# A change to a kernel

A Trainium2 kernel in Tile. Each change is traced through the code before it is run; then its result is given, and at the end why.

## The inputs

From the reference program:

~~~python
kernel_name = 'mk_sandwich_d1_jaxref_r4_4a7449'
_drawn_inputs = setup_inputs
def setup_inputs(seed: int=0):
    np.random.seed(seed)
    _w = jnp.asarray
    def _L0_attn_setup():
        import jax, jax.numpy as jnp
        import numpy as np
        import math
        HIDDEN = 512
        NUM_HEADS = 16
        HEAD_SIZE = HIDDEN // NUM_HEADS
        BATCH = 2
        SEQ = 512
        key = jax.random.key(seed)
        k_x, k_wq, k_bq, k_wo, k_bo = jax.random.split(key, 5)
        scale_in = 1.0 / math.sqrt(HIDDEN)
        return {'x': jax.random.normal(k_x, (BATCH, SEQ, HIDDEN), dtype=jnp.float32), 'Wqkv': jax.random.normal(k_wq, (HIDDEN, 3 * HIDDEN), dtype=jnp.float32) * scale_in, 'bqkv': jax.random.normal(k_bq, (3 * HIDDEN,), dtype=jnp.float32) * 0.01, 'Wo': jax.random.normal(k_wo, (HIDDEN, HIDDEN), dtype=jnp.float32) * scale_in, 'bo': jax.random.normal(k_bo, (HIDDEN,), dtype=jnp.float32) * 0.01}
    _L0_attn_in = _L0_attn_setup()
    def _L0_ffn_setup():
        import jax, jax.numpy as jnp
        import numpy as np
        ZERO_POINT = 128.0
        def _dequant(wq, scale):
            return (wq.astype(jnp.float32) - ZERO_POINT) * scale[:, None]
        key = jax.random.key(seed)
        ks = jax.random.split(key, 7)
        H, I = (512, 2048)
        B, S = (2, 512)
        hidden_state = jax.random.normal(ks[0], (B, S, H), dtype=jnp.float32)
        gate_w = jax.random.randint(ks[1], (I, H), 0, 64, dtype=jnp.int32)
        up_w = jax.random.randint(ks[2], (I, H), 0, 64, dtype=jnp.int32)
        down_w = jax.random.randint(ks[3], (H, I), 0, 64, dtype=jnp.int32)
        gate_scale = jax.random.uniform(ks[4], (I,), dtype=jnp.float32) * 0.02
        up_scale = jax.random.uniform(ks[5], (I,), dtype=jnp.float32) * 0.02
        down_scale = jax.random.uniform(ks[6], (H,), dtype=jnp.float32) * 0.02
        return {'hidden_state': hidden_state, 'gate_w': gate_w, 'gate_scale': gate_scale, 'up_w': up_w, 'up_scale': up_scale, 'down_w': down_w, 'down_scale': down_scale}
    _L0_ffn_in = _L0_ffn_setup()
    _d = {'L0_attn_x': _L0_attn_in['x'], 'L0_attn_Wqkv': _L0_attn_in['Wqkv'], 'L0_attn_bqkv': _L0_attn_in['bqkv'], 'L0_attn_Wo': _L0_attn_in['Wo'], 'L0_attn_bo': _L0_attn_in['bo'], 'L0_ffn_gate_w': _L0_ffn_in['gate_w'], 'L0_ffn_gate_scale': _L0_ffn_in['gate_scale'], 'L0_ffn_up_w': _L0_ffn_in['up_w'], 'L0_ffn_up_scale': _L0_ffn_in['up_scale'], 'L0_ffn_down_w': _L0_ffn_in['down_w'], 'L0_ffn_down_scale': _L0_ffn_in['down_scale']}
    _x0 = _d['L0_attn_x']
    _d['L0_attn_x'] = jax.random.normal(jax.random.fold_in(jax.random.key(seed), 1), (4, 1024, 512), dtype=_x0.dtype)
    del _x0
    return _d
def setup_inputs(seed=0):
    import zlib
    import numpy as np
    out = dict(_drawn_inputs(seed))
    spreads = {}
    factors = {}
    for name, (base, spread) in spreads.items():
        noise = np.random.default_rng([zlib.crc32(name.encode()), seed]).standard_normal(out[name].shape)
        drawn = base * np.exp(spread * noise) if base else spread * noise
        out[name] = jnp.asarray(drawn.astype(out[name].dtype))
    for name, factor in factors.items():
        out[name] = (out[name] * factor).astype(out[name].dtype)
    return out
~~~

## The kernel

This version passes the check below.

~~~python
import math
from contextlib import ExitStack
import concourse.bass as bass
import concourse.tile as tile
from concourse import mybir
from concourse.bass import ts
from concourse.masks import make_identity
from concourse._compat import with_exitstack
F32 = mybir.dt.float32
F32R = mybir.dt.float32r
BF16 = mybir.dt.bfloat16
I32 = mybir.dt.int32
AF = mybir.ActivationFunctionType
ALU = mybir.AluOpType
AX = mybir.AxisListType
P = 128
MASKED = -10000.0
ZERO_POINT = 128.0
EPS = 1e-5
EXACT = 4096.0 - ZERO_POINT
@with_exitstack
def tile_attn_ffn_sandwich(
    ctx: ExitStack,
    tc: tile.TileContext,
    x: bass.AP,
    wqkv: bass.AP,
    bqkv: bass.AP,
    wo: bass.AP,
    bo: bass.AP,
    gate_wt: bass.AP,
    gate_s: bass.AP,
    up_wt: bass.AP,
    up_s: bass.AP,
    down_wt: bass.AP,
    down_s: bass.AP,
    out: bass.AP,
):
    nc = tc.nc
    B, S, H = x.shape
    I = gate_wt.shape[1]
    HC = H // P
    D = 32
    HPB = P // D
    NJ = S // P
    NT = B * NJ
    IC = I // P
    GT = 4
    RSQ = 1.0 / math.sqrt(D)
    IB = 256
    pre = {}
    keep = ctx.enter_context(tc.tile_pool(name="keep", bufs=1))
    dram = ctx.enter_context(
        tc.tile_pool(name="between", bufs=1, space=bass.MemoryType.DRAM)
    )
    x2 = dram.tile([B, S, H], F32, tag="x2", name="x2")
    ident = keep.tile([P, P], F32, tag="ident", name="ident")
    make_identity(nc, ident)
    minus_half = keep.tile([P, 1], F32, tag="minus_half", name="minus_half")
    nc.gpsimd.memset(minus_half, -0.5)
    def mean_rstd(pool, tiles, name):
        n = len(tiles)
        mv = pool.tile([P, n, 2], F32, tag="mv", name=f"mv_{name}")
        for i, t in enumerate(tiles):
            st = pool.tile([P, 6], F32, tag="st", name=f"st_{name}_{i}")
            nc.vector.bn_stats(st, t)
            nc.vector.bn_aggr(mv[:, i, :], st)
        rs = pool.tile([P, n], F32, tag="rs", name=f"rs_{name}")
        nc.gpsimd.tensor_scalar_add(rs, mv[:, :, 1], EPS)
        nc.gpsimd.tensor_tensor(
            mv[:, :, 1], rs, minus_half.to_broadcast((P, n)), ALU.pow
        )
        return mv
    def normalized(dst, src, mv, i):
        nc.vector.tensor_scalar(
            dst, src, mv[:, i, 0:1], mv[:, i, 1:2], ALU.subtract, ALU.mult
        )
    with ExitStack() as actx:
        pctx = actx.enter_context(ExitStack())
        wproj = pctx.enter_context(tc.tile_pool(name="a_proj", bufs=1))
        pxn = pctx.enter_context(tc.tile_pool(name="a_xn", bufs=2))
        def right(name, bufs):
            return actx.enter_context(tc.tile_pool(name=name, bufs=bufs, side="right"))
        e1, e2, e3, p4 = right("a_e1", 1), right("a_e2", 2), right("a_e3", 3), right("a_4", 4)
        cpool = right("a_w", 1)
        p1, p2, p3 = right("a_1", 1), right("a_2", 2), right("a_3", 3)
        ppt = right("a_pt", 5)
        ps_st = actx.enter_context(
            tc.tile_pool(name="a_st", bufs=1, space=bass.MemoryType.PSUM)
        )
        ps_big = actx.enter_context(
            tc.tile_pool(name="a_big", bufs=2, space=bass.MemoryType.PSUM)
        )
        ps_acc = actx.enter_context(
            tc.tile_pool(name="a_acc", bufs=1, space=bass.MemoryType.PSUM)
        )
        wsrc = wqkv.rearrange("(c p) n -> p c n", p=P)
        w_in = {}
        def load_w(hb, parts):
            for which in parts:
                t = wproj.tile([P, HC, P], F32, tag=f"w{which}{hb}", name=f"w{which}{hb}")
                o = which * H + hb * P
                nc.scalar.dma_start(t, wsrc[:, :, o : o + P])
                w_in[which, hb] = t
        wo_sb = cpool.tile([P, HC, H], F32, tag="wo", name="wo_sb")
        b_sb = cpool.tile([P, 3 * HC], F32, tag="b_in", name="b_sb")
        bo_sb = e1.tile([P, H], F32, tag="bo", name="bo_sb")
        nc.scalar.dma_start(b_sb, bqkv)
        load_w(0, range(2))
        rest = [lambda: load_w(0, [2])]
        for hb in range(1, HC):
            rest += [lambda hb=hb, k=k: load_w(hb, [k]) for k in range(3)]
        rest += [
            lambda: nc.scalar.dma_start(wo_sb, wo.rearrange("(c p) n -> p c n", p=P)),
            lambda: nc.scalar.dma_start(bo_sb, bo.to_broadcast((P, H))),
        ]
        bq_sb = cpool.tile([P, HC], F32, tag="bq", name="bq_sb")
        nc.vector.tensor_scalar_mul(bq_sb, b_sb[:, :HC], RSQ)
        ident_bf = cpool.tile([P, P], BF16, tag="ident_bf", name="ident_bf")
        nc.vector.tensor_copy(ident_bf, ident)
        bound = cpool.tile([P, P], F32, tag="bound", name="bound")
        nc.gpsimd.memset(bound, 3.0e38)
        nc.gpsimd.affine_select(
            out=bound, in_=bound, compare_op=ALU.is_ge, fill=MASKED, base=0,
            pattern=[[-1, P]], channel_multiplier=1,
        )
        zero = cpool.tile([P, 1], F32, tag="zero", name="zero")
        nc.gpsimd.memset(zero, 0.0)
        masked = cpool.tile([P, 1], F32, tag="masked", name="masked")
        nc.gpsimd.memset(masked, MASKED)
        ones = cpool.tile([P, D], F32, tag="ones", name="ones")
        nc.gpsimd.memset(ones, 1.0)
        ones_bf = cpool.tile([P, P], BF16, tag="ones_bf", name="ones_bf")
        nc.gpsimd.memset(ones_bf, 1.0)
        sel = cpool.tile([P, P], BF16, tag="sel", name="sel")
        nc.gpsimd.memset(sel, 0.0)
        for h in range(HPB):
            nc.gpsimd.memset(sel[h * D : h * D + 3, h * D : (h + 1) * D], 1.0)
        behind = e1.tile([P, S], F32, tag="behind", name="behind")
        nc.gpsimd.iota(
            behind, pattern=[[-1, S]], base=S - 1, channel_multiplier=0,
            allow_small_or_imprecise_dtypes=True,
        )
        least = [
            cpool.tile([P, 4, HPB], F32, tag=f"least{g}", name=f"least{g}")
            for g in range(S // 512)
        ]
        for g, t in enumerate(least):
            nc.gpsimd.memset(t, -MASKED)
        nc.gpsimd.affine_select(
            out=least[-1], in_=least[-1], compare_op=ALU.is_gt, fill=3.0e38,
            base=4 * P - 1, pattern=[[-P, 4], [0, HPB]], channel_multiplier=-1,
        )
        wide = [
            cpool.tile([P, 4, HPB, D], BF16, tag=f"wide{k}", name=f"wide{k}")
            for k in range(2)
        ]
        for t in wide:
            nc.gpsimd.memset(t, 0.0)
        blocks = [
            src[r * P : (r + 1) * P, k * 512 : (k + 1) * 512]
            for src in (gate_wt, up_wt, down_wt)
            for r in range(src.shape[0] // P)
            for k in range(src.shape[1] // 512)
        ]
        fits = keep.tile([1, 1], I32, tag="fits", name="fits")
        greatest = keep.tile([P, len(blocks)], F32, tag="greatest", name="greatest")
        actx.enter_context(
            tc.manual_schedule(
                engines={
                    mybir.EngineType.PE, mybir.EngineType.Activation,
                    mybir.EngineType.DVE, mybir.EngineType.Pool, mybir.EngineType.SP,
                }
            )
        )
        G = S // 512
        steps = [(b, hb, g) for b in range(B) for hb in range(HC) for g in range(G)]
        at = {}
        n_periods = 0
        for step in steps:
            at[step] = n_periods
            n_periods += 4 * (step[2] + 1)
        LEAD = 12
        state = {}
        later = []
        def by_columns(out, pairs):
            for c, (lhsT, rhs) in enumerate(pairs):
                for k in range(P // D):
                    nc.tensor.matmul(
                        out[k * D : (k + 1) * D, :],
                        lhsT=lhsT[:, k * D : (k + 1) * D],
                        rhs=rhs,
                        start=(c == 0),
                        stop=(c == len(pairs) - 1),
                    )
        def maxima(step, jj, k, halves, alone=False):
            b, hb, g = step
            if ("nm", step) not in state:
                state["nm", step] = e3.tile(
                    [P, 2, 4, HPB], F32, tag="nm", name=f"nm_{b}_{hb}_{g}"
                )
            nm = state["nm", step]
            qT, kT = state["q", b, hb], state["k", b, hb]
            j = 4 * g + jj
            n = min((j + 1) * P - 512 * k, 512)
            for u in halves:
                pool, tag = (ps_st, "st") if alone and u else (ps_big, "big")
                sc = pool.tile(
                    [P, 2, 512], F32, tag=tag,
                    name=f"sc_{b}_{hb}_{j}_{k}_{u}",
                )
                for h in (2 * u, 2 * u + 1):
                    nc.tensor.matmul(
                        sc[:, h % 2, :n],
                        lhsT=qT[h * D : (h + 1) * D, ts(j, P)],
                        rhs=kT[h * D : (h + 1) * D, 512 * k : 512 * k + n],
                        start=True,
                        stop=True,
                    )
                if k == g:
                    nc.vector.tensor_tensor(
                        sc[:, :, n - P : n], sc[:, :, n - P : n],
                        bound.unsqueeze(1).to_broadcast((P, 2, P)), ALU.min,
                    )
                nc.vector.tensor_reduce(
                    nm[:, k, jj, 2 * u : 2 * u + 2], sc[:, :, :n], AX.X, ALU.max, negate=True
                )
        def shift_parts(step):
            g = step[2]
            nm = state["nm", step]
            m = nm[:, 0]
            if g:
                nc.vector.tensor_tensor(m, m, nm[:, 1], ALU.min)
            nc.vector.tensor_tensor(m, m, least[g], ALU.min)
            w = wide[g % 2]
            nc.vector.tensor_copy(w[:, :, :, 0], m)
            nc.vector.tensor_tensor(m, m, w[:, :, :, 0], ALU.subtract)
            nc.vector.tensor_copy(w[:, :, :, 1], m)
            nc.vector.tensor_tensor(w[:, :, :, 2], m, w[:, :, :, 1], ALU.subtract)
        def shift_rows(step):
            b, hb, g = step
            w = wide[g % 2]
            pm = ps_big.tile([P, 4, P], BF16, tag="big", name=f"pm_{b}_{hb}_{g}")
            for jj in range(4):
                nc.tensor.transpose(
                    pm[:, jj, :], w[:, jj].rearrange("p h d -> p (h d)"), ident_bf
                )
            mT = p3.tile([P, 512], BF16, tag="mT", name=f"mT_{b}_{hb}_{g}")
            nc.scalar.copy(mT, pm.rearrange("p j n -> p (j n)"))
            state["mT", step] = mT
        def masked_part(step):
            b, hb, g = step
            mT, vl = state["mT", step], state["vl", b, hb]
            pb = ps_big.tile([P, 512], F32, tag="big", name=f"pb_{b}_{hb}_{g}")
            nc.tensor.matmul(pb, lhsT=sel, rhs=mT, start=True, stop=True)
            t1 = e2.tile([P, 512], F32, tag="t1", name=f"t1_{b}_{hb}_{g}")
            nc.scalar.activation(t1, pb, AF.Exp, bias=masked)
            t2 = e2.tile([P, 512], F32, tag="t2", name=f"t2_{b}_{hb}_{g}")
            def counts():
                if g == G - 1:
                    nc.gpsimd.memset(t1[:, 511:512], 0.0)
                nc.gpsimd.tensor_tensor(t2, behind[:, ts(g, 512)], t1, ALU.mult)
            def sums():
                nc.gpsimd.tensor_tensor(t1, t1, vl[:, 512 * g + 1 : 512 * g + 513], ALU.mult)
            later.extend((counts, sums))
            state["extra", step] = t1, t2
        def weights(step, c, halves):
            b, hb, g = step
            qT, kT, mT = state["q", b, hb], state["k", b, hb], state["mT", step]
            q0 = max(c * P, 512 * g)
            n = 512 * (g + 1) - q0
            st = {}
            for u in halves:
                pool, tag = (ps_big, "big") if u and len(halves) > 1 else (ps_st, "st")
                st[u] = pool.tile([P, 2, 512], F32, tag=tag, name=f"st_{b}_{hb}_{g}_{c}_{u}")
            heads = [h for u in halves for h in (2 * u, 2 * u + 1)]
            for h in heads:
                nc.tensor.matmul(
                    st[h // 2][:, h % 2, :n],
                    lhsT=ones_bf[h * D : h * D + 3, :],
                    rhs=mT[h * D : h * D + 3, 512 - n :],
                    start=True,
                    stop=False,
                )
            for h in heads:
                nc.tensor.matmul(
                    st[h // 2][:, h % 2, :n],
                    lhsT=kT[h * D : (h + 1) * D, ts(c, P)],
                    rhs=qT[h * D : (h + 1) * D, q0 : q0 + n],
                    start=False,
                    stop=True,
                )
            for u in halves:
                pT = ppt.tile([P, 2, 512], F32, tag="pT", name=f"pT_{b}_{hb}_{g}_{c}_{u}")
                nc.scalar.activation(pT[:, :, :n], st[u][:, :, :n], AF.Exp)
                if c >= 4 * g:
                    nc.gpsimd.affine_select(
                        out=pT[:, :, :P], in_=pT[:, :, :P], compare_op=ALU.is_ge, fill=0.0,
                        base=0, pattern=[[0, 2], [1, P]], channel_multiplier=-1,
                    )
                state["pT", step, c, u] = pT
        def values(step, c):
            b, hb, g = step
            v = state["vt", b, hb]
            n = 512 * (g + 1) - max(c * P, 512 * g)
            first, last = c == 0, c == 4 * g + 3
            if first:
                for t in ("po", "pd"):
                    state[t] = ps_acc.tile([P, 512], F32, tag=t, name=f"{t}_{b}_{hb}_{g}")
            pT = [state.pop(("pT", step, c, u)) for u in range(2)]
            for t in ("po", "pd"):
                for h in range(HPB):
                    nc.tensor.matmul(
                        state[t][h * D : (h + 1) * D, 512 - n :],
                        lhsT=v[:, c, h * D : (h + 1) * D] if t == "po" else ones,
                        rhs=pT[h // 2][:, h % 2, :n],
                        start=first,
                        stop=last,
                    )
        def finish(step):
            b, hb, g = step
            if g == 0:
                state["o", b, hb] = p2.tile(
                    [P, S], F32, tag=f"o{hb}", name=f"o_{b}_{hb}"
                )
            o = state["o", b, hb]
            t1, t2 = state.pop(("extra", step))
            nc.vector.tensor_tensor(t2, state["pd"], t2, ALU.add)
            nc.vector.tensor_tensor(t1, state["po"], t1, ALU.add)
            def divide(k):
                nc.vector.reciprocal(t2[:, ts(k, P)], t2[:, ts(k, P)])
                nc.gpsimd.tensor_tensor(
                    o[:, ts(4 * g + k, P)], t1[:, ts(k, P)], t2[:, ts(k, P)], ALU.mult
                )
            for k in range(4):
                later.append(lambda k=k: divide(k))
        def ln_load(b, j):
            xr = e3.tile([P, H], F32, tag="xr", name=f"xr_{b}_{j}")
            nc.sync.dma_start(xr, x[b, j * P : (j + 1) * P, :])
            state["xr", b, j] = xr
        def ln_stats(b, j):
            state["mv", b, j] = mean_rstd(p4, [state["xr", b, j]], f"a{b}_{j}")
        def ln_norm(b, j):
            xn = e2.tile([P, H], F32, tag="xn", name=f"xn_{b}_{j}")
            normalized(xn, state.pop(("xr", b, j)), state.pop(("mv", b, j)), 0)
            state["xn", b, j] = xn
        def ln_turn(b, j):
            if j == 0:
                state["xnT", b] = pxn.tile([P, HC, S], F32, tag="xnT", name=f"xnT_{b}")
            xn = state.pop(("xn", b, j))
            pt = ps_big.tile([P, HC, P], F32, tag="big", name=f"xt_{b}_{j}")
            for c in range(HC):
                nc.tensor.transpose(pt[:, c, :], xn[:, ts(c, P)], ident)
            nc.scalar.copy(state["xnT", b][:, :, ts(j, P)], pt)
        def project(b, hb, which, q):
            xnT = state["xnT", b]
            name = "qkv"[which], b, hb
            if name not in state:
                state[name] = (p3 if which < 2 else p1).tile(
                    [P, S], F32, tag=f"in{which}", name=f"in_{b}_{hb}_{which}"
                )
            pq = ps_big.tile([P, 256], F32, tag="big", name=f"pq_{b}_{hb}_{which}_{q}")
            by_columns(pq, [(w_in[which, hb][:, c, :], xnT[:, c, ts(q, 256)]) for c in range(HC)])
            t = state[name][:, ts(q, 256)]
            if which == 0:
                nc.scalar.activation(t, pq, AF.Identity, bias=bq_sb[:, hb : hb + 1], scale=RSQ)
            else:
                bias = b_sb[:, which * HC + hb : which * HC + hb + 1]
                nc.scalar.activation(t, pq, AF.Identity, bias=bias)
        def turn_v(b, hb, half):
            if half == 0:
                state["vt", b, hb] = p2.tile([P, NJ, P], F32, tag="vt", name=f"vt_{b}_{hb}")
            vT = state["v", b, hb]
            pv = ps_big.tile([P, 4, P], F32, tag="big", name=f"pv_{b}_{hb}_{half}")
            for i in range(4):
                nc.tensor.transpose(pv[:, i, :], vT[:, ts(4 * half + i, P)], ident)
            nc.vector.tensor_copy(state["vt", b, hb][:, 4 * half : 4 * half + 4, :], pv)
        def later_v(b, hb):
            vl = e2.tile([P, S + 1], F32, tag="vl", name=f"vl_{b}_{hb}")
            state["vl", b, hb] = vl
            nc.gpsimd.memset(vl[:, S : S + 1], 0.0)
            nc.vector.tensor_tensor_scan(
                vl[:, S - 1 :: -1], state.pop(("v", b, hb))[:, ::-1],
                zero.to_broadcast((P, S)), 0.0, ALU.add, ALU.add,
            )
        def project_out(b, j, half):
            if half == 0:
                xo = e2.tile([P, H], F32, tag="xo", name=f"xo_{b}_{j}")
                nc.sync.dma_start(xo, x[b, j * P : (j + 1) * P, :])
                state["y"] = e2.tile([P, H], F32, tag="y", name=f"y_{b}_{j}"), xo
            y, xo = state["y"]
            py = ps_big.tile([P, 256], F32, tag="big", name=f"py_{b}_{j}_{half}")
            by_columns(
                py, [(state["o", b, c][:, ts(j, P)], wo_sb[:, c, ts(half, 256)]) for c in range(HC)]
            )
            nc.vector.tensor_tensor(y[:, ts(half, 256)], py, bo_sb[:, ts(half, 256)], ALU.add)
            if half == 1:
                state["ymv", b, j] = mean_rstd(p4, [y], f"o{b}_{j}"), y, xo
        def store_out(b, j):
            mv, y, xo = state.pop(("ymv", b, j))
            normalized(y, y, mv, 0)
            nc.gpsimd.tensor_tensor(xo, xo, y, ALU.add)
            nc.sync.dma_start(x2[b, j * P : (j + 1) * P, :], xo)
        def look_load(n):
            if n < len(blocks):
                state["look", n] = e2.tile([P, 512], I32, tag="look", name=f"look_{n}")
                nc.sync.dma_start(state["look", n], blocks[n])
        def look(n):
            nc.vector.tensor_reduce(
                greatest[:, n : n + 1], state.pop(("look", n)), AX.X, ALU.max,
                apply_absolute_value=True,
            )
            look_load(n + 1)
        def ffn_begin():
            pctx.close()
            pool = ctx.enter_context(tc.tile_pool(name="pre", bufs=1))
            tiles = {
                "gs": [P, IC], "us": [P, IC], "ds": [P, H], "rows": [P, GT, H],
                "hi": [P, HC, GT * P], "lo": [P, HC, GT * P],
                "g": [P, HC, IB], "u": [P, HC, IB], "d": [P, IB // P, H],
            }
            for k, shape in tiles.items():
                dtype = F32 if k in ("gs", "us", "ds", "rows") else F32R
                pre[k] = pool.tile(shape, dtype, tag=f"pre_{k}", name=f"pre_{k}")
            raw = actx.enter_context(tc.tile_pool(name="a_raw", bufs=1))
            for i in range(GT):
                nc.sync.dma_start(pre["rows"][:, i, :], x2[0, i * P : (i + 1) * P, :])
            for k, src in (
                ("g", gate_wt.rearrange("(c p) i -> p c i", p=P)[:, :, :IB]),
                ("u", up_wt.rearrange("(c p) i -> p c i", p=P)[:, :, :IB]),
                ("d", down_wt.rearrange("(k p) h -> p k h", p=P)[:, : IB // P, :]),
            ):
                state["raw", k] = raw.tile(tiles[k], I32, tag=f"raw_{k}", name=f"raw_{k}")
                nc.sync.dma_start(state["raw", k], src)
            nc.sync.dma_start(pre["gs"], gate_s)
            nc.sync.dma_start(pre["us"], up_s)
            nc.sync.dma_start(pre["ds"], down_s.to_broadcast((P, H)))
        def ffn_stage(i):
            if i < GT:
                row = pre["rows"][:, i, :]
                xn = e2.tile([P, H], F32, tag="xn", name=f"xn2_{i}")
                normalized(xn, row, mean_rstd(p4, [row], f"f{i}"), 0)
                state["xn2", i] = xn
            if i > 0:
                xn = state.pop(("xn2", i - 1))
                pt = ps_big.tile([P, HC, P], F32, tag="big", name=f"xt2_{i - 1}")
                for c in range(HC):
                    nc.tensor.transpose(pt[:, c, :], xn[:, ts(c, P)], ident)
                hi, lo = (pre[k][:, :, ts(i - 1, P)] for k in ("hi", "lo"))
                nc.scalar.copy(hi, pt)
                nc.vector.tensor_tensor(lo, pt, hi, ALU.subtract)
            if i < 3:
                k = "gud"[i]
                nc.vector.tensor_scalar_add(pre[k], state.pop(("raw", k)), -ZERO_POINT)
        def check_weights():
            pf = ps_big.tile([P, P], F32, tag="big", name="pf")
            most = p4.tile([P, 1], F32, tag="most", name="most")
            nc.vector.tensor_reduce(most, greatest, AX.X, ALU.max)
            nc.tensor.transpose(pf[:1, :], most, ident)
            top = p4.tile([1, 1], F32, tag="top", name="top")
            nc.vector.tensor_reduce(top, pf[:1, :], AX.X, ALU.max)
            nc.vector.tensor_scalar(fits, top, EXACT, None, ALU.is_le)
        FULL = 1.75
        lanes = {k: [] for k in ("qk", "v", "out")}
        whole = {k: [] for k in ("rows", "ln", "turn")}
        emitted = {}
        def put(lane, cost, due, ready, f, *args):
            lane.append((cost, due, ready, f, args))
        def count(what):
            emitted[what] = emitted.get(what, 0) + 1
        def in_piece(b, hb, which, q):
            project(b, hb, which, q)
            count(("v" if which == 2 else "qk", b, hb))
        def ln_stage(b, j):
            if j < NJ:
                ln_load(b, j)
            if 0 <= j - 1 < NJ:
                ln_stats(b, j - 1)
            if 0 <= j - 2 < NJ:
                ln_norm(b, j - 2)
            if 0 <= j - 3 < NJ:
                ln_turn(b, j - 3)
            count(("ln", b))
        def turn_piece(b, hb, half):
            turn_v(b, hb, half)
            if half:
                later_v(b, hb)
        def out_piece(b, j, half):
            if half == 0 and ("ymv", b, j - 1) in state:
                store_out(b, j - 1)
            project_out(b, j, half)
        NQ = S // 256
        for b in range(B):
            here, after = at[b, 0, 0], at[b, 0, 0] + n_periods // B
            for j in range(NJ + 3):
                put(whole["ln"], 0, here - 24, lambda p, t=here - 46: p >= t, ln_stage, b, j)
            for hb in range(HC):
                i = at[b, hb, 0]
                for q in range(NQ):
                    for which in range(2):
                        put(lanes["qk"], FULL, i - LEAD - 1,
                            lambda p, b=b, i=i: p >= i - 24 and emitted.get(("ln", b)) == NJ + 3,
                            in_piece, b, hb, which, q)
                early = 2 if (b, hb) == (B - 1, HC - 1) else 0
                for q in range(NQ):
                    put(lanes["v"], FULL, i - 4 - 2 * early,
                        lambda p, b=b, i=i - early:
                            p >= i - 11 and emitted.get(("ln", b)) == NJ + 3,
                        in_piece, b, hb, 2, q)
                for half in range(2):
                    put(whole["turn"], 0, i - 2,
                        lambda p, b=b, hb=hb, n=NQ // 2 * (half + 1):
                            emitted.get(("v", b, hb), 0) >= n,
                        turn_piece, b, hb, half)
            for j in range(NJ):
                for half in range(2):
                    due = after + (36 if b == B - 2 else 15)
                    put(lanes["out"], FULL, min(due, n_periods - 1 if j < 4 else n_periods + 9),
                        lambda p, t=after - 5 if j < 4 else after + 3: p >= t,
                        out_piece, b, j, half)
            put(lanes["out"], 0.1, due, lambda p: True, store_out, b, NJ - 1)
        def heads(of, p):
            return sorted(
                (lane[0][1], k) for k, lane in of.items() if lane and lane[0][2](p)
            )
        def piece(lane):
            cost, due, ready, f, args = lane.pop(0)
            f(*args)
            return cost
        spare = [0.0]
        def rate(p):
            may = sorted(w[:2][::-1] for lane in lanes.values() for w in lane if w[2](p))
            got = total = 0.0
            for due, cost in may:
                total += cost
                got = max(got, total / max(due + 1 - p, 1))
            return got
        def fill(p, most):
            while most > 0:
                ahead = heads(lanes, p)
                if not ahead:
                    spare[0] = min(spare[0], FULL)
                    return
                due, k = ahead[0]
                if spare[0] < lanes[k][0][0] / 2 and due > p:
                    return
                spare[0] -= piece(lanes[k])
                most -= 1
        def fill_whole(p):
            ahead = heads(whole, p)
            if ahead:
                piece(whole[ahead[0][1]])
            return bool(ahead)
        while emitted.get(("ln", 0)) != NJ + 3:
            piece(whole["ln"])
            if emitted["ln", 0] >= NJ:
                rest.pop(0)()
            turned = emitted["ln", 0] - 3
            if turned > 0 and turned % 2 == 0:
                for _ in range(2):
                    piece(lanes["qk"])
        assert emitted["qk", 0, 0] == 2 * NQ
        units = []
        for step in steps:
            g = step[2]
            units += [(step, jj, 0) for jj in range(4) if g]
            units += [(step, jj, g) for jj in (3, 2, 1, 0)]
        tiles = [(step, c) for step in steps for c in range(4 * (step[2] + 1))]
        looks = iter(range(len(blocks)))
        look_load(0)
        for p in range(-LEAD, n_periods + 1):
            unit = units[p + LEAD] if p + LEAD < len(units) else None
            now = tiles[p] if 0 <= p < n_periods else None
            before = tiles[p - 1] if p >= 1 else None
            spare[0] = max(spare[0], -FULL / 2) + rate(p)
            if rest:
                rest.pop(0)()
            for u in range(2):
                if now and (unit or u == 0):
                    weights(*now, [u] if unit else range(2))
                if unit and now:
                    maxima(*unit, [1 - u])
                elif unit and u == 0:
                    maxima(*unit, range(2), alone=True)
                if later:
                    later.pop(0)()
                if u == 0:
                    if before:
                        values(*before)
                        if before[1] == 4 * before[0][2] + 3:
                            finish(before[0])
                    if not fill_whole(p) and (not now or now[1] - 4 * now[0][2] > 1):
                        fill(p, 1)
            if unit and unit[1:] == (0, unit[0][2]):
                shift_parts(unit[0])
                put(whole["rows"], 0, p, lambda q, p=p: q > p, shift_rows, unit[0])
            if now and now[1] == 1:
                put(whole["rows"], 0, p + 1, lambda q, p=p: q > p, masked_part, now[0])
            fill(p, 9)
            if p >= 0 and p % 4 != 3:
                n = next(looks, None)
                if n is not None:
                    look(n)
            if p > at[B - 1, HC - 1, 0] - LEAD and not pre and not (lanes["qk"] or lanes["v"]):
                ffn_begin()
                for i in range(GT + 1):
                    put(whole["ln"], 0, n_periods, lambda q, t=p + 3 + i: q >= t, ffn_stage, i)
                put(whole["ln"], 0, n_periods, lambda q: True, check_weights)
        for k in ("rows", "ln", "turn"):
            assert not whole[k], (k, len(whole[k]))
        while later:
            later.pop(0)()
        assert next(looks, None) is None and pre
        while lanes["out"]:
            piece(lanes["out"])
        assert not any(lanes.values()), lanes
    def ffn(exact):
        MM = F32R if exact else F32
        with ExitStack() as fctx:
            fctx.enter_context(
                tc.manual_schedule(
                    engines={
                        mybir.EngineType.PE, mybir.EngineType.Activation,
                        mybir.EngineType.DVE, mybir.EngineType.Pool,
                    }
                )
            )
            def pool(name, bufs, **kw):
                return fctx.enter_context(
                    tc.tile_pool(name=name, bufs=bufs, reuse_waits="tile", **kw)
                )
            wpool = pool("f_w", 1)
            p1 = pool("f_1", 1)
            p3 = pool("f_3", 3)
            p2 = pool("f_2", 2)
            p4 = pool("f_4", 4)
            spool = pool("f_stage", 3)
            e1 = pool("f_e", 1)
            ps_acc = pool("f_acc", 1, space=bass.MemoryType.PSUM)
            ps_gu = pool("f_gu", 4, space=bass.MemoryType.PSUM)
            gs_sb, us_sb, ds_sb = pre["gs"], pre["us"], pre["ds"]
            gw, uw, dw = [], [], []
            gsrc = gate_wt.rearrange("(c p) i -> p c i", p=P)
            usrc = up_wt.rearrange("(c p) i -> p c i", p=P)
            dsrc = down_wt.rearrange("(k p) h -> p k h", p=P)
            def load_blocks(k):
                for blocks, what, src, shape in (
                    (gw, "g", gsrc[:, :, ts(k, IB)], [P, HC, IB]),
                    (uw, "u", usrc[:, :, ts(k, IB)], [P, HC, IB]),
                    (dw, "d", dsrc[:, ts(k, IB // P), :], [P, IB // P, H]),
                ):
                    raw = spool.tile(shape, I32, tag="raw", name=f"raw_{what}{k}")
                    nc.sync.dma_start(raw, src)
                    w = wpool.tile(shape, MM, tag=f"{what}{k}", name=f"{what}{k}")
                    nc.vector.tensor_scalar_add(w, raw, -ZERO_POINT)
                    blocks.append(w)
            rows, means, xns, normed = {}, {}, {}, {}
            def load_rows(t0):
                b, j = divmod(t0, NJ)
                t = p2.tile([P, GT, H], F32, tag="x2", name=f"x2_{t0}")
                rows[t0] = [t[:, i, :] for i in range(GT)]
                for i, row in enumerate(rows[t0]):
                    nc.sync.dma_start(row, x2[b, (j + i) * P : (j + i + 1) * P, :])
            def layernorm_means(t0, tiles):
                mv = mean_rstd(p4, [rows[t0][i] for i in tiles], f"f{t0 + tiles[0]}")
                for k, i in enumerate(tiles):
                    means[t0 + i] = mv, k
            def layernorm_tile(t0, i):
                if i == 0:
                    if exact and t0 // GT % 2 == 0:
                        normed[t0] = [pre["hi"], pre["lo"]]
                    else:
                        normed[t0] = [
                            (p1 if exact else p2).tile(
                                [P, HC, GT * P], MM, tag=f"xnT2{k}", name=f"xnT2{k}_{t0}"
                            )
                            for k in range(1 + exact)
                        ]
                xn = p2.tile([P, H], F32, tag="xn2", name=f"xn2_{t0 + i}")
                normalized(xn, rows[t0][i], *means[t0 + i])
                xns[t0 + i] = xn
            def layernorm_turn(t0, i):
                xn = xns.pop(t0 + i)
                pt = ps_gu.tile([P, HC, P], F32, tag="gu", name=f"xt2_{t0 + i}")
                for c in range(HC):
                    nc.tensor.transpose(pt[:, c, :], xn[:, ts(c, P)], ident)
                parts = [t[:, :, ts(i, P)] for t in normed[t0]]
                nc.scalar.copy(parts[0], pt)
                if exact:
                    nc.vector.tensor_tensor(parts[1], pt, parts[0], ALU.subtract)
            def gate_up(t0, i):
                pg = ps_gu.tile([P, 512], F32, tag="gu", name=f"pg_{t0}_{i}")
                pu = ps_gu.tile([P, 512], F32, tag="gu", name=f"pu_{t0}_{i}")
                xnT = normed[t0]
                for dst, w in ((pg, gw), (pu, uw)):
                    for c in range(HC):
                        for k, part in enumerate(xnT):
                            nc.tensor.matmul(
                                dst,
                                lhsT=w[i * P // IB][:, c, ts(i % (IB // P), P)],
                                rhs=part[:, c, :],
                                start=(c == 0 and k == 0),
                                stop=(c == HC - 1 and k == len(xnT) - 1),
                            )
                s = p2.tile([P, 512], F32, tag="s", name=f"s_{t0}_{i}")
                nc.scalar.activation(s, pg, AF.Silu, scale=gs_sb[:, i : i + 1])
                h = (p2 if exact else p3).tile([P, 512], F32, tag="h", name=f"h_{t0}_{i}")
                nc.vector.scalar_tensor_tensor(
                    h, pu, us_sb[:, i : i + 1], s, ALU.mult, ALU.mult
                )
                if not exact:
                    return [h]
                parts = [
                    p3.tile([P, 512], F32R, tag=f"h{k}", name=f"h{k}_{t0}_{i}")
                    for k in range(2)
                ]
                nc.scalar.copy(parts[0], h)
                nc.vector.tensor_tensor(parts[1], h, parts[0], ALU.subtract)
                return parts
            acc = {}
            def down(t0, i, h, tiles=range(GT)):
                if i == 0:
                    acc[t0] = [
                        ps_acc.tile([P, H], F32, tag=f"acc{t}", name=f"acc_{t0}_{t}")
                        for t in range(GT)
                    ]
                for t in tiles:
                    for k, part in enumerate(h):
                        nc.tensor.matmul(
                            acc[t0][t],
                            lhsT=part[:, ts(t, P)],
                            rhs=dw[i * P // IB][:, i % (IB // P), :],
                            start=(i == 0 and k == 0),
                            stop=(i == IC - 1 and k == len(h) - 1),
                        )
            def empty(t0, i):
                if i == 0:
                    out_y[t0] = e1.tile([P, GT, H], F32, tag="y2", name=f"y2_{t0}"), {}
                nc.vector.tensor_tensor(out_y[t0][0][:, i, :], acc[t0][i], ds_sb, ALU.mult)
            def measure(t0, i):
                y, mv = out_y[t0]
                mv[i] = mean_rstd(p4, [y[:, i, :]], f"y{t0 + i}")
            def store(t0, i, last=False):
                y, mv = out_y[t0]
                b, j = divmod(t0 + i, NJ)
                normalized(y[:, i, :], y[:, i, :], mv[i], 0)
                add = nc.vector if last else nc.gpsimd
                add.tensor_tensor(y[:, i, :], y[:, i, :], rows[t0][i], ALU.add)
                nc.sync.dma_start(out[b, j * P : (j + 1) * P, :], y[:, i, :])
            out_y = {}
            if exact:
                for blocks, k in (gw, "g"), (uw, "u"), (dw, "d"):
                    blocks.append(pre[k])
                rows[0] = [pre["rows"][:, i, :] for i in range(GT)]
                normed[0] = [pre["hi"], pre["lo"]]
            else:
                load_rows(0)
                layernorm_means(0, range(GT))
                for i in range(GT):
                    layernorm_tile(0, i)
                    layernorm_turn(0, i)
                load_blocks(0)
            kept = []
            for t0 in range(0, NT, GT):
                for i in range(IC):
                    kept.append((t0, i, gate_up(t0, i)))
                    if t0 == 0 and i % 2 == 0 and i < IC - 2:
                        load_blocks(i // 2 + 1)
                    was, nxt = t0 - GT, t0 + GT
                    if was >= 0 and 1 <= i <= 2:
                        for t in (2 * i - 2, 2 * i - 1):
                            measure(was, t)
                    if was >= 0 and 2 <= i <= 5:
                        store(was, i - 2)
                    if nxt < NT and i == 5:
                        load_rows(nxt)
                    if nxt < NT and i == 7:
                        layernorm_means(nxt, range(GT))
                    if nxt < NT and 0 <= i - 9 < GT:
                        layernorm_turn(nxt, i - 9)
                    if nxt < NT and 0 <= i - 8 < GT:
                        layernorm_tile(nxt, i - 8)
                    if len(kept) > 1 and (nxt < NT or i < IC - 2):
                        done = kept.pop(0)
                        down(*done)
                        if done[1] == IC - 1:
                            for t in range(GT):
                                empty(done[0], t)
            t0 = NT - GT
            for t in range(GT + 1):
                if t < GT:
                    for step in kept[:-1]:
                        down(*step, [t])
                if t > 0:
                    down(*kept[-1], [t - 1])
                    if t > 1:
                        empty(t0, t - 2)
                        measure(t0, t - 2)
                    if t > 2:
                        store(t0, t - 3)
            empty(t0, GT - 1)
            measure(t0, GT - 1)
            store(t0, GT - 2)
            store(t0, GT - 1, last=True)
    all_fit = nc.values_load(fits, min_val=0, max_val=1)
    with tc.If(all_fit == 1) as branch:
        ffn(True)
    with branch.Else():
        ffn(False)
def kernel(**inputs):
    import numpy as np
    import concourse.bacc as bacc
    from concourse.bass_utils import run_bass_kernel_spmd
    a = {k: np.asarray(v) for k, v in inputs.items()}
    x = a["L0_attn_x"]
    columns = lambda v: np.ascontiguousarray(v.reshape(-1, P).T)
    row = lambda v: np.ascontiguousarray(v.reshape(1, -1))
    given = {
        "x": x,
        "wqkv": a["L0_attn_Wqkv"],
        "bqkv": columns(a["L0_attn_bqkv"]),
        "wo": a["L0_attn_Wo"],
        "bo": row(a["L0_attn_bo"]),
        "gate_wt": np.ascontiguousarray(a["L0_ffn_gate_w"].T),
        "gate_s": columns(a["L0_ffn_gate_scale"]),
        "up_wt": np.ascontiguousarray(a["L0_ffn_up_w"].T),
        "up_s": columns(a["L0_ffn_up_scale"]),
        "down_wt": np.ascontiguousarray(a["L0_ffn_down_w"].T),
        "down_s": row(a["L0_ffn_down_scale"]),
    }
    nc = bacc.Bacc("TRN2", target_bir_lowering=False, num_devices=1)
    arrays, args = {}, []
    for name, v in given.items():
        v = np.ascontiguousarray(v)
        arrays[f"in_{name}"] = v
        args.append(
            nc.dram_tensor(f"in_{name}", v.shape, mybir.dt.from_np(v.dtype), kind="ExternalInput").ap()
        )
    args.append(nc.dram_tensor("out_0", x.shape, F32, kind="ExternalOutput").ap())
    with tile.TileContext(nc) as tc:
        tile_attn_ffn_sandwich(tc, *args)
    r = run_bass_kernel_spmd(nc, [arrays], core_ids=[0])
    return r.results[0]["out_0"]
~~~

## The check

Each version is built for the chip and then run in the instruction-level simulator with its race detector on. The run must end, and the outputs must be finite and agree with the reference within bounds. A version can fail by a data race, a semaphore race, a deadlock, NaN or inf, wrong values, a read of memory that it has not written, or a refusal by the build. The simulator fills memory that was never written with NaN and refuses most reads of bytes that still belong to an earlier tile. Tile gives a tile its slot at its first write; tiles of one tag take their slots in the order in which the code first writes them, while other ready work may be reordered; a deadlock over slots is found when the kernel is built.

## Change 1, to the kernel above

~~~diff
--- before.py
+++ after.py
@@ -375,7 +375,7 @@
                 nc.tensor.transpose(pv[:, i, :], vT[:, ts(4 * half + i, P)], ident)
             nc.vector.tensor_copy(state["vt", b, hb][:, 4 * half : 4 * half + 4, :], pv)
         def later_v(b, hb):
-            vl = e2.tile([P, S + 1], F32, tag="vl", name=f"vl_{b}_{hb}")
+            vl = e1.tile([P, S + 1], F32, tag="vl", name=f"vl_{b}_{hb}")
             state["vl", b, hb] = vl
             nc.gpsimd.memset(vl[:, S : S + 1], 0.0)
             nc.vector.tensor_tensor_scan(
~~~

### Trace

1. The diff has one hunk. In `later_v`, `vl`, shape [P, S + 1] F32, tag "vl", moves from `e2` (bufs=2) to `e1` (bufs=1). Both are right-side SBUF pools. `e1` otherwise holds the tags "bo" and "behind". No PSUM bank, index or explicit semaphore changes.

2. Space and legality. S is 1024, so `vl` takes 1025 * 4 = 4100 bytes per partition. There were two slots and now there is one, so the need shrinks. The memset on gpsimd and the scan on vector keep their operands. No tag "vl" existed in `e1`. This closes on the numbers.

3. Who touches `vl`. Writers: `nc.gpsimd.memset(vl[:, S : S + 1], 0.0)` and the vector scan. Reader: `sums`, `nc.gpsimd.tensor_tensor(t1, t1, vl[:, 512 * g + 1 : ...], ALU.mult)`, once for each g. So vl(0,0) lives until `sums` of step (0,0,1), and vl(0,1) first takes a slot at its Pool memset. `manual_schedule` names Pool, so Pool work is taken in written order. Question: is the vl(0,1) memset written before the (0,0,1) `sums`?

4. The clock. G = 2, so each hb takes 4 + 8 = 12 periods. `at` is 0 for (0,0,0), 4 for (0,0,1) and 12 for (0,1,0). For step (0,0,1), tile c=1 is p=5. There `masked_part` is put with `q > p`, so it runs at p=6 at the earliest. Only then does `later.extend((counts, sums))` queue the read.

5. The v pieces of hb=1 are ready from p >= 12 - 11 = 1, due at 8, cost 1.75 each, four of them. The qk pieces of hb=2 are ready from p=0, due at 11, eight of them.

6. `spare` before p=0. At p=-12 eight qk pieces of hb=1 give 14/12 = 1.167; one is emitted, leaving -0.583. At p=-11 four v pieces of hb=0 join: 19.25/11 = 1.75. The rate stays 1.75, one piece a period, through p=-1, with v of hb=0 at -11 to -8. Spare ends at -0.583. The first vl(0,0) comes from the turn at p=-7; its slot is free.

7. First window.
   - p=0: rate 14/12, spare 0.583, below 0.875, nothing emitted.
   - p=1: rate 21/11 = 1.909, spare 2.492; v piece 1, leaving 0.742.
   - p=2: rate 19.25/10 = 1.925, spare 2.667; v pieces 2 and 3, leaving -0.833.
   - p=3: rate 15.75/9 = 1.75, spare 0.917; v piece 4.
   The always-ready 0.1-cost stores have dues of 63 and later and do not set the maximum.

8. `fill_whole` takes one entry a period, by least due.
   - p=2: `masked_part` of (0,0,0), due 2.
   - p=3: turn half 0 of hb=1, due 10, ready since two v pieces were emitted at p=2; the layernorm entries of b=1 are due at 24 and lose.
   - p=4: `shift_rows` of (0,1,0), due 3, put at p=3 when unit index 15 ended.
   - p=5: no rows entry is ready, as `masked_part` of (0,0,1) is put only at the end of this period. Turn half 1, due 10, wins with four v pieces counted.
   So `later_v(0, 1)` is written at p=5.

9. Result on Pool. The memset of vl(0,1) precedes `sums` of (0,0,1), which is written after p=6. With one slot, the memset needs vl(0,0) released; that release needs every accessor of vl(0,0), including the later `sums` on the same in-order Pool stream. Neither can go first. Two slots held both tiles over this overlap.

10. Could `later` drain the read sooner? No: `sums` does not exist before `masked_part` runs at p=6. Could reordering help? The manual schedule covers Pool, and DVE, which holds the scan. No stale read arises instead, since Tile makes the slot wait for the old tile's accessors.

11. Weighing. Space, operands and values show no other fault. The slot cycle arises already between hb=0 and hb=1 of the first batch, and does not depend on run-time timing, because the emission order is fixed by Python. The forecast is a deadlock over the single "vl" slot, found when the kernel is built.

Verdict before the run: it deadlocks (chance of passing: 3 in 100).

### Result

The version deadlocked.

~~~text
DeadlockException: Deadlock detected!
Tile look_6_1261 (needed by I-1262, InstDMACopy from kernel.py::406) is waiting for a slot of tag 'look' of pool 'a_e2' (bufs=2); all of that tag's slots are held by look_4_1134, look_5_1201.
Tile vl_0_1_1165 (needed by I-1166, InstMemset from kernel.py::380) is waiting for a slot of tag 'vl' of pool 'a_e1' (bufs=1); all of that tag's slots are held by vl_0_0_638.
Tile pb_0_0_1_1224 (needed by I-1225, InstMatmult from kernel.py::254) is waiting for a slot of tag 'big' of pool 'a_big' (bufs=2); all of that tag's slots are held by sc_0_1_5_0_0_1175, sc_0_1_6_0_1_1210.
If the tiles on a line above must be live at the same time, raise bufs= for their tag or give some of them another tag.
  line 839, in kernel: with tile.TileContext(nc) as tc:
~~~

## Trying a fix

Steps 8 and 9 found it: `vl_0_1_1165`, needed by memset I-1166, waits for the one `vl` slot held by `vl_0_0_638`, whose last `sums` is written later on Pool. The repair must write each `later_v` after all earlier `sums`, keeping one slot.

~~~diff
--- before.py
+++ after.py
@@ -262,4 +262,5 @@
             def sums():
                 nc.gpsimd.tensor_tensor(t1, t1, vl[:, 512 * g + 1 : 512 * g + 513], ALU.mult)
+                count("sums")
             later.extend((counts, sums))
             state["extra", step] = t1, t2
@@ -509,6 +510,8 @@
                 for half in range(2):
                     put(whole["turn"], 0, i - 2,
-                        lambda p, b=b, hb=hb, n=NQ // 2 * (half + 1):
-                            emitted.get(("v", b, hb), 0) >= n,
+                        lambda p, b=b, hb=hb, n=NQ // 2 * (half + 1),
+                        m=half * G * (b * HC + hb):
+                            emitted.get(("v", b, hb), 0) >= n
+                            and emitted.get("sums", 0) >= m,
                         turn_piece, b, hb, half)
             for j in range(NJ):
~~~

Half 1 of a turn now waits until `G` sums per earlier head are written, so every reader of the old `vl` precedes the new memset. For hb=1 that is p=7 instead of p=5, before its first use at p=14 and before the next v projection at p=13. The last head's early v projection starts at p=71, while the preceding turn opens near p=67. Layernorm entries shift slightly; that interleaving is the remaining risk. Chance of passing: 90 in 100.

The patched version passed the check.

The run confirms that one `vl` slot is enough once the turn's second half waits for the earlier `sums`; it was simulated, not run on a chip. Two periods given before the run were wrong: they fit two batches, but `x` has four. The last head starts at period 180, so its early v projection is ready from p=167, and the preceding turn opens near p=163; the margin of four periods is the same. The patch cures the fault for the check and keeps the whole change. Two `vl` tiles can no longer overlap, which the change itself imposes. The gate also holds back the second `turn_v`, whose transposes need no `vl` slot; gating `later_v` alone would order less. The two hunks were tested only together.

## Why change 1 failed

A slot returns only after every accessor of its old tile, and `manual_schedule` keeps Pool work in written order. A new tile's first write on Pool therefore cannot stand ahead of the old tile's last read there when both share one slot. Before the change, `bufs=2` in `e2` gave the next head's tile a slot of its own.

On a chip. The build stops while the instructions are being ordered, so no program exists and nothing reaches a chip.

The trace in hindsight. The forecast was right. Steps 8 and 9 decided it, and they hold. The trace followed the Pool side of the cycle and did not follow how the blocked work would spread to the "big" and `look` slots, which the message also lists. The result bears out step 11's claim that the cycle arises between hb=0 and hb=1 of the first batch. The patched version passed with the single slot kept, so the order of emission with one slot was the fault and the slot count alone was not.

To carry over. When a change cuts `bufs` for a tag used under a manual schedule, find where the next tile's first write is written relative to the old tile's last reader, counting reads deferred through queues such as `later`.
